# A change to a kernel

A Trainium2 kernel in raw Bass. Each change is traced through the code before it is run; then its result is given, and at the end why.

## The inputs

From the reference program:

~~~python
kernel_name = 'mk_adaln_ffn_d4_seqx_r4_4025f2'
~~~

The reference program's inputs, by name, type and shape:

~~~text
x: float32 [64, 64, 256]
fside_Bx1x1024x16_0: float32 [64, 1, 256, 16]
cond_1024: float32 [64, 256]
L0_cond_W: float32 [256, 256]
L0_cond_fc_bias: float32 [256]
L0_ffn_weight: float32 [256, 256]
L0_ffn_aux_weight1: float32 [256, 256]
L0_ffn_aux_weight2: float32 [256, 256]
L0_ffn_bias: float32 [256]
L1_cond_Wx: float32 [256, 1024]
L1_cond_Wh: float32 [256, 1024]
L1_cond_b: float32 [1024]
L1_ffn_W_r: float32 [256, 256]
L1_ffn_W_k: float32 [256, 256]
L1_ffn_W_v: float32 [256, 256]
L1_ffn_mu_r: float32 [256]
L1_ffn_mu_k: float32 [256]
L2_cond_Wx: float32 [256, 1024]
L2_cond_Wh: float32 [256, 1024]
L2_cond_b: float32 [1024]
L2_ffn_attn_mask: bool [1024, 1024]
L2_ffn_Wg: float32 [256, 16]
L2_ffn_Wq: float32 [16, 256, 64]
L2_ffn_bq: float32 [16, 64]
L2_ffn_Wkv: float32 [16, 256, 128]
L2_ffn_bkv: float32 [16, 128]
L2_ffn_Wo: float32 [16, 64, 256]
L2_ffn_bo: float32 [256]
L2_ffn_ln_g: float32 [256]
L2_ffn_ln_b: float32 [256]
L3_cond_W: float32 [256, 512]
L3_cond_b: float32 [256]
L3_cond_alpha: float32 [256]
L3_ffn_w_gate: float32 [1024, 256]
L3_ffn_w_up: float32 [1024, 256]
L3_ffn_w_down: float32 [256, 1024]
~~~

## The kernel

This version passes the check below. Parts that the changes do not touch are left out, as marked.

~~~python
from contextlib import ExitStack
import concourse.bass as bass
from concourse import mybir
F32 = mybir.dt.float32
F16 = mybir.dt.float16
BF16 = mybir.dt.bfloat16
U32 = mybir.dt.uint32
ACT = mybir.ActivationFunctionType
ALU = mybir.AluOpType
AX = mybir.AxisListType.X
P = 128
N = 64
T = 64
D = 256
KB = D // P
TOK = N * T
# ... lines 17 to 21 left out
CT = 4
CC = CT * N
NC = T // CT
HS = 64.0
WS = 256.0
NH = 16
CAP = N // NH
DH = 64
NT = TOK // P
INNER = 1024
# ... lines 32 to 37 left out
NVEC = 50
NCON = 220
def build(nc, a, out):
    with ExitStack() as ctx:
# ... lines 42 to 45 left out
        res = sb("res", [P, KB, TOK])
        h1 = sb("h1", [P, KB, T + 1, N])
        h2 = sb("h2", [P, KB, T, N])
        area_w = sb("area_w", [P, 3 * KB * G4])
        area_h = sb("area_h", [P, 4 * KB * G4], F16)
        area_x = sb("area_x", [P, 4 * CT * G4 * N // P])
        area_s = sb("area_s", [P, 7 * KB * D + 3584])
        def view(area, at, *shape):
            n = 1
            for x in shape:
                n *= x
            v = area[:, at:at + n]
            if len(shape) == 1:
                return v
            names = "abcde"[:len(shape)]
            return v.rearrange(f"p ({' '.join(names)}) -> p {' '.join(names)}",
                               **{m: x for m, x in zip(names[:-1], shape)})
# ... lines 63 to 100 left out
        vec = sb("vec", [P, NVEC])
# ... lines 102 to 106 left out
        cmask, inhalf, offhalf = con[:, 200:204], con[:, 204:206], con[:, 206:208]
        pmagic, nmagic = con[:, 208:209], con[:, 209:210]
        pround, nround = con[:, 210:211], con[:, 211:212]
        own_time = con[:, 212:220]
# ... lines 111 to 136 left out
        bank = [ctx.enter_context(nc.psum_tensor(f"bank{j}", [P, 512], F32)) for j in range(8)]
        ld = {k: sem(f"loaded_{k}") for k in ("small", "wd", "w0", "w1", "wx0", "wx1", "wh0", "wh1")}
        ldg = [sem(f"loaded_group{g}") for g in range(NG)]
        S = {}
        def sg(name):
            if name not in S:
                S[name] = sem(name)
            return S[name]
# ... lines 145 to 151 left out
        BO, LNG, LNB, B3, ALPHA, BQ, BK = 24, 26, 28, 30, 32, 34, 42
# ... lines 153 to 219 left out
        def l0_dve(dve):
# ... lines 221 to 238 left out
            def add_row(g):
                for j in range(KB):
# ... lines 241 to 243 left out
                    dve.tensor_tensor(ypre[:, j, :].rearrange("p (t n) -> p t n", n=GN),
                                      bank[3 + 3 * j][:].rearrange("p (t n) -> p t n", n=GN),
                                      cb[:, j, g * GN:(g + 1) * GN].unsqueeze(1).to_broadcast([P, T, GN]),
                                      ALU.add).then_inc(sg("y_added"), 1)
# ... lines 248 to 290 left out
        def l0_act(act):
            act.preload_act_table(ACT.Gelu)
            sums = [2]
            def junk_free():
                act.wait_ge(sg("abs"), sums[0])
# ... lines 296 to 310 left out
            def beside(g):
                if g == 0:
                    act.wait_ge(sg("init"), 7)
                    act.activation(muabs[:, 0:4], vec[:, MUR:MUR + 4], ACT.Abs).then_inc(sg("abs"), 1)
# ... lines 315 to 358 left out
        def mix_bound(dve):
            dve.wait_ge(sg("abs"), 2)
            dve.tensor_tensor(bcol, muabs[:, 0:4], muabs[:, 4:8], ALU.add).then_inc(sg("bound"), 1)
            dve.wait_ge(sg("bound"), 1)
            dve.tensor_reduce(one(bd, MU), bcol, AX, ALU.max).then_inc(sg("bound"), 1)
        def key_bound(dve):
# ... lines 365 to 367 left out
            dve.tensor_reduce(one(bd, KQ), kbound, AX, ALU.max).then_inc(sg("bound"), 1)
            dve.tensor_tensor(kbsq, kbound, kbound, ALU.mult).then_inc(sg("bound"), 1)
        def sum_bounds(dve):
            dve.wait_ge(sg("bound_ps"), 2)
            dve.tensor_reduce(one(bd, VB), bank[7][:, 2:4], AX, ALU.max).then_inc(sg("bound"), 1)
            dve.wait_ge(sg("abs"), ABS_ALL)
            dve.tensor_reduce(one(bd, X1), xsum, AX, ALU.add).then_inc(sg("bound"), 1)
            dve.wait_ge(sg("bound"), 7)
            dve.tensor_scalar(one(bd, X1), one(bd, X1), 1.0, None, ALU.add).then_inc(sg("bound"), 1)
# ... lines 377 to 424 left out
        def split_high(act, name, p):
# ... lines 426 to 428 left out
            act.activation(hi, raw_, ACT.Identity, scale=s).then_inc(sg("split_hi"), 1)
        def split_low(dve, name, p):
            dve.wait_ge(sg("split_hi"), split_at(name, p))
            raw_, hi, lo, s = piece(name, p)
            dve.scalar_tensor_tensor(lo, raw_, s, hi, ALU.mult, ALU.subtract).then_inc(sg("split_lo"), 1)
        def f_high(act, j):
            act.activation(fwh[:, j], wsm[:, 4 + j], ACT.Identity, scale=s_fw[j]).then_inc(sg("split_hi"), 1)
# ... lines 436 to 439 left out
        def bias_tile(dve, l):
            for b0, b1, half in ((0, 2, 1), (2, 4, 0), (4, 8, 1)):
                dve.tensor_scalar(biasp[l][:, b0:b1, :], vec[:, GB[l] + b0:GB[l] + b1].unsqueeze(2)
                                  .to_broadcast([P, b1 - b0, N]), s_bias[half][l], None, ALU.mult)\
                   .then_inc(sg("bias"), 1)
# ... lines 445 to 449 left out
        def seed(act, l):
            def put(s):
                act.copy(gbank(l, s)[:], biasp[l].rearrange("p b n -> p (b n)")).then_inc(sg(f"seed{l}"), 1)
            return put
        def first_seeds(act, l):
            act.wait_ge(sg("bias"), 3 * l + 3)
# ... lines 456 to 458 left out
        def state_high(act):
            act.wait_ge(sg("bound"), SCALES)
            for l in range(2):
                act.activation(shi[l][:], cond[:], ACT.Identity, scale=s_cond).then_inc(sg("split_hi"), 1)
# ... lines 463 to 508 left out
        def wave_pe(pe):
# ... lines 510 to 516 left out
            def x_part(l, c, s):
                t = CT * c + s
                pe.wait_ge(sg(f"seed{l}"), t + 1)
                if s == 0:
                    pe.wait_ge(sg(("x1_split", "x2_split")[l]), c + 1)
# ... lines 522 to 578 left out
        def wave_act(act):
# ... lines 580 to 589 left out
            def tanh_cell(l, c, s):
                t = CT * c + s
                act.wait_ge(sg(f"cell{l}"), t + 1)
                act.activation(tc[l][:], cel[l][:], ACT.Tanh, scale=0.5).then_inc(sg(f"tanhC{l}"), 1)
# ... lines 594 to 605 left out
            def key_square(c):
# ... lines 607 to 609 left out
                act.copy(flat3(ksh[:, 0]), flat3(ksq)).then_inc(sg("f_high"), 1)
            def inner(q, s, l):
                st = stages(q)
                f = st["F"]
                if f is not None:
                    if (s, l) == (0, 0):
                        mix_high("k", f)
                    if (s, l) == (1, 0):
                        act.wait_ge(sg("f_done"), 3 * f + F_AT["k"])
                        act.activation(flat3(kact), bank[1][:], ACT.Relu, scale=s_relu).then_inc(sg("k_relu"), 1)
# ... lines 620 to 622 left out
                    if (s, l) == (2, 0):
                        act.wait_ge(sg("f_done"), 3 * f + F_AT["r"])
                        act.activation(flat3(rg), bank[0][:], ACT.Tanh, scale=s_rt).then_inc(sg("r_tanh"), 1)
# ... lines 626 to 655 left out
        def wave_dve(dve):
            def x_low(l, c):
                high, split = (("x1_high", "x1_split"), ("x2_high", "x2_split"))[l]
                dve.wait_ge(sg(high), c + 1)
                dve.scalar_tensor_tensor(buf((xs, x2s)[l], c, 1), tokens(c), s_x[l], buf((xs, x2s)[l], c, 0),
                                         ALU.mult, ALU.subtract).then_inc(sg(split), 1)
            def cell(l, c, s):
# ... lines 663 to 665 left out
                dve.scalar_tensor_tensor(mi[l], g[:, 0:2, :], 1.0, g[:, 2:4, :], ALU.add, ALU.mult)\
                   .then_inc(sg(f"own{l}"), 1)
                dve.wait_ge(sg(f"tanhB{l}"), t + 1)
                dve.scalar_tensor_tensor(mf[l], g[:, 4:6, :], 1.0, cel[l][:], ALU.add, ALU.mult)\
                   .then_inc(sg(f"own{l}"), 1)
                dve.wait_ge(sg(f"own{l}"), 2 * t + 2)
                dve.scalar_tensor_tensor(cel[l][:], mf[l], 0.5, mi[l], ALU.mult, ALU.add)\
                   .then_inc(sg(f"cell{l}"), 1)
            def state(l, c, s):
# ... lines 675 to 679 left out
                dve.scalar_tensor_tensor(ht, g[:, 6:8, :].rearrange("p k (a n) -> p k a n", a=1), 1.0, as4(tc[l]),
                                         ALU.add, ALU.mult).then_inc(sg(f"state{l}"), 1)
# ... lines 682 to 688 left out
            def difference(c):
                if not first(c):
                    dve.wait_ge(sg("state0"), CT * (c + 1))
                dve.tensor_tensor(dms.rearrange("p k (t n) -> p k t n", n=N), h1[:, :, bass.ds(CT * c + 1, CT), :],
                                  h1[:, :, bass.ds(CT * c, CT), :], ALU.subtract).then_inc(sg("diff"), 1)
            def mix(name, c, k):
# ... lines 695 to 697 left out
                dve.scalar_tensor_tensor(xmix[j][:, k, :], dms[:, k, :], vec[:, m + k:m + k + 1],
                                         step_tokens(k, CT * c), ALU.mult, ALU.add).then_inc(sg("mixed"), 1)
            def mix_low(name, c):
                j = "rk".index(name)
                dve.wait_ge(sg("f_high"), 3 * c + F_AT[name])
                dve.scalar_tensor_tensor(flat3(xmh[:, j, 1]), flat3(xmix[j]), s_mix, flat3(xmh[:, j, 0]),
                                         ALU.mult, ALU.subtract).then_inc(sg("f_low"), 1)
# ... lines 705 to 713 left out
            def residual(c):
                dve.wait_ge(sg("v_gated"), c + 1)
                dve.scalar_tensor_tensor(tokens(c), vg, s_v, tokens(c), ALU.mult, ALU.add).then_inc(sg("x2_done"), 1)
# ... lines 717 to 769 left out
        htok = h1[:].rearrange("p k t n -> p (k t n)")[:, 0:NT * D].rearrange("p (u d) -> p u d", d=D)
        wqkv = view(area_w, 0, NH, KB, 3 * DH)
        wo = area_h[:].bitcast(F32)[:, 0:NH // 2 * D].rearrange("p (m d) -> p m d", m=NH // 2)
        hgt = view(area_x, 0, KB, NT * P)
        aot = hgt
        gtb = view(area_s, 0, NT, 2, N)
        prep = view(area_s, 4096, NT, NH, CAP)
        bv = view(area_s, 4096, NH // 2, 2, DH)
        HG = NH // 4
        pblk = [view(area_s, 5120 + 512 * j, 4 * HG, 8, CAP) for j in range(2)]
        pt = [view(area_s, 6144 + 256 * j, 256) for j in range(2)]
        att = [view(area_s, 6656 + 64 * j, 4 * HG, CAP) for j in range(2)]
        lgs = view(area_x, 3072, NT, NH)
        m8, i8 = view(area_x, 3584, NT, 8), view(area_x, 3840, NT, 8).bitcast(U32)
        f8, s8 = view(area_x, 7168, NT, 8), view(area_x, 7424, NT, 8)
        lmax, lsum, lrec, sel = (tiny[:, 32 * j:32 * j + 32] for j in range(4))
        sel2 = tiny[:, 176:192].rearrange("p (u j) -> p u j", j=2)
        amax, asum, arec = ([tiny[0:32, 192 + 12 * j + at:196 + 12 * j + at] for j in range(2)] for at in (0, 4, 8))
        area_q = h2[:].rearrange("p k t n -> p (k t n)")
        qk = view(area_q, 0, NH // 2, 2, NT * P // NH)
        vt = view(area_q, 4096, NH // 2, 2, 2, DH)
        gbt = [view(area_q, 6144 + 256 * j, 2, P) for j in range(4)]
        avt = view(area_q, 6144, NH // 2, NT * P // NH)
        aok = [view(area_q, 6144 + D * j, D) for j in range(4)]
# ... lines 794 to 817 left out
        def back(dve, g):
            dve.wait_ge(sg("yn_t"), g + 1)
            for k in range(KB):
                o = res[:, k, CC * g:CC * (g + 1)]
                dve.scalar_tensor_tensor(o, bank[TURN_BANK[g]][:, k * CC:(k + 1) * CC], vec[:, LNG + k:LNG + k + 1], o,
                                         ALU.mult, ALU.add).then_inc(sg("x3_done"), 1)
        def z_high(act, g):
            act.wait_ge(sg("x3_done"), KB * (g + 1))
            z = slice(CC * g, CC * (g + 1))
            act.activation(zsp[:, 0, :, z], res[:, :, z], ACT.Identity, scale=s_z).then_inc(sg("z_hi"), 1)
# ... lines 828 to 835 left out
        NP_ = NH // 2
        def l2_loads(sp):
            sp.wait_ge(sg("x_parts1"), NC)
            sp.dma_start(wqkv, a["wqkv"]).then_inc(sg("ld_wqkv"), 16)
            sp.wait_ge(sg("gates1"), T)
            sp.dma_start(wo, a["wo"]).then_inc(sg("ld_wo"), 16)
            sp.wait_ge(sg("pt_done"), NT // 2)
# ... lines 843 to 856 left out
        def chosen_turn(pe, d):
            if d < 2:
                pe.wait_ge(sg("tanhB0"), T)
            else:
                pe.wait_ge(sg("topk"), 1 + 25 * (d - 2) + 16)
            pe.wait_ge(sg("prep"), d + 1)
            for t in range(4):
                q = 4 * d + t
                pe.transpose(bank[4 + d % 2][:, t * P:(t + 1) * P], prep[:, 2 * q:2 * q + 2], ident)\
                  .then_inc(sg("pt_done"), 1)
        def expo(act, d):
            act.wait_ge(sg("lg_shift"), d + 1)
            act.activation(lgs[:, 8 * d:8 * d + 8], lgs[:, 8 * d:8 * d + 8], ACT.Exp, scale=0.5)\
               .then_inc(sg("act_out"), 1)
        def shift(dve, d):
            e = slice(8 * d, 8 * d + 8)
            b4 = bank[3][:, 0:8 * NH].rearrange("p (i h) -> p i h", h=NH)
            dve.wait_ge(sg("lg_ps"), d + 1)
            dve.tensor_reduce(lmax[:, e], b4, AX, ALU.max).then_inc(sg("lmax"), 1)
            dve.wait_ge(sg("lmax"), d + 1)
            dve.tensor_tensor(lgs[:, e], b4, lmax[:, e].unsqueeze(2).to_broadcast([P, 8, NH]), ALU.subtract)\
               .then_inc(sg("lg_shift"), 1)
        def soft(dve, d):
            e = slice(8 * d, 8 * d + 8)
            dve.wait_ge(sg("act_out"), d + 1)
            dve.tensor_reduce(lsum[:, e], lgs[:, e], AX, ALU.add).then_inc(sg("lsum"), 1)
            dve.wait_ge(sg("lsum"), 2 * d + 1)
            dve.reciprocal(lrec[:, e], lsum[:, e]).then_inc(sg("lsum"), 1)
            dve.wait_ge(sg("lsum"), 2 * d + 2)
            dve.tensor_tensor(prep[:, e], lgs[:, e].unsqueeze(3).to_broadcast([P, 8, NH, CAP]),
                              lrec[:, e].unsqueeze(2).unsqueeze(3).to_broadcast([P, 8, NH, CAP]), ALU.mult)\
               .then_inc(sg("prep"), 1)
        def empty(dve, d):
            dve.memset(f8, -1000.0).then_inc(sg("topk"), 1)
        def vals(u):
            return bank[4 + u // 8 % 2][:, (u % 8) * N:(u % 8 + 1) * N]
        def largest_probs(dve, d):
            dve.wait_ge(sg("pt_done"), 4 * d + 4)
            for u in range(8 * d, 8 * d + 8):
                dve.max(m8[:, u, :], vals(u)).then_inc(sg("topk"), 1)
        def indices(dve, d):
            for u in range(8 * d, 8 * d + 8):
                dve.wait_ge(sg("topk"), 1 + 25 * d + u % 8 + 1)
                dve.max_index(i8[:, u, :], m8[:, u, :], vals(u)).then_inc(sg("topk"), 1)
        def chosen(dve, d):
            e = slice(8 * d, 8 * d + 8)
            dve.wait_ge(sg("topk"), 1 + 25 * d + 16)
            dve.tensor_scalar(f8[:, e, 0:CAP], i8[:, e, 0:CAP], -1.0, None, ALU.mult).then_inc(sg("topk"), 1)
            dve.wait_ge(sg("topk"), 1 + 25 * d + 17)
            for u in range(8 * d, 8 * d + 8):
                dve.max(s8[:, u, :], f8[:, u, :]).then_inc(sg("topk"), 1)
            dve.wait_ge(sg("topk"), 1 + 25 * d + 25)
            dve.tensor_tensor(f8[:, e, 0:CAP], s8[:, e, 0:CAP], cmask.unsqueeze(1).to_broadcast([P, 8, CAP]),
                              ALU.mult).then_inc(sg("dv"), 1)
            dve.wait_ge(sg("dv"), 4 * d + 1)
            dve.tensor_reduce(sel[:, e], f8[:, e, 0:CAP], AX, ALU.add).then_inc(sg("dv"), 1)
            dve.wait_ge(sg("dv"), 4 * d + 2)
            for j in range(2):
                dve.tensor_scalar(sel2[:, :, j], sel[:, e], inhalf[:, j:j + 1], offhalf[:, j:j + 1], ALU.mult, ALU.add)\
                   .then_inc(sg("dv"), 1)
# ... lines 917 to 932 stand in the diff
            else:
                pe.wait_ge(sg("k_relu"), NC)
                pe.wait_ge(sg("v_gated"), NC)
            if g + 1 > NC - 2:
# ... lines 937 to 943 left out
        def turn_copy(act, g):
            if g == 0:
                act.wait_ge(sg("mixed"), 2 * KB * NC)
            act.wait_ge(sg("htok_t"), g + 1)
            act.mul(htok[:, 2 * g:2 * g + 2, :].rearrange("p u d -> p (u d)"), bank[g % 3][:], 0.5)\
               .then_inc(sg("htok"), 1)
        def l2_pe(pe):
# ... lines 951 to 955 left out
            for g in range(NT // 2):
                if g == 0:
                    pe.wait_ge(sg("htok"), NT // 2)
# ... lines 959 to 965 left out
                mm.then_inc(sg("gb_turned"), 1)
                if g >= 1:
                    gather(pe, g - 1)
# ... lines 969 to 975 stand in the diff
            score_products(pe, 0)
# ... lines 977 to 999 stand in the diff
                        pe.wait_ge(sg("aok"), u - 3)
                    for k in range(KB):
                        mm = pe.transpose(bank[4 + u % 4][:, k * P:(k + 1) * P], aot[:, k, u * P:(u + 1) * P], ident)
# ... lines 1003 to 1007 left out
                        pe.wait_ge(sg("y"), v - 3)
                    pe.matmul(bank[v % 4][:, 0:D], gtb[:, v], aok[v % 4], start=True, stop=True)\
                      .then_inc(sg("y_ps"), 1)
# ... lines 1011 to 1017 stand in the diff
            for x in range(2):
                for j in range(2):
                    h = 2 * m + j
# ... lines 1021 to 1025 left out
            if m >= 4 and m % 2 == 0:
                pe.wait_ge(sg("vt"), m // 2 - 1)
            for hf in range(2):
                for j in range(2):
                    h = 2 * m + j
                    for s in range(2):
                        for k in range(KB):
                            mm = pe.matmul(bank[2 + m // 2 % 2][64 * s:64 * s + 64,
                                                               256 * (m % 2) + 128 * hf + 64 * j:][:, 0:DH],
                                           chosen_tokens(k, h, 128 * hf + 64 * s, 64), wqkv[:, h, k, 2 * DH:3 * DH],
                                           start=(k == 0), stop=(k == KB - 1))
# ... lines 1037 to 1043 stand in the diff
            if G:
                pe.wait_ge(sg("pblk"), 1)
            for hf in range(2):
                for m in range(HG):
                    for r in range(4):
                        for j in range(2):
                            e = slice(P * hf + 32 * r, P * hf + 32 * r + 32)
                            at = 32 * (HG * hf + m)
# ... lines 1052 to 1055 left out
        def scores_turned(pe, G):
            pe.wait_ge(sg("att"), 4 * G + 4)
            for hf in range(2):
                mm = pe.transpose(bank[0][0:32, P * hf:P * hf + P],
                                  att[G][:, 2 * HG * hf:2 * HG * (hf + 1)].rearrange("p a c -> p (a c)"), ident)
            mm.then_inc(sg("att_t"), 1)
        def weights_turned(pe, G):
            pe.wait_ge(sg("pt"), 5 * G + 5)
            for hf in range(2):
# ... lines 1065 to 1072 stand in the diff
                    for j in range(2):
                        for r in range(4):
                            e = slice(32 * r, 32 * r + 32)
                            at = 256 * G + 32 * (2 * m + hf)
                            mm = pe.matmul(bank[4 + r][64 * j:64 * j + 64, at:at + 32], vt[e, HG * G + m, hf, j, :],
                                           pblk[G][e, pair_block(G, hf, m, j)].rearrange("p t c -> p (t c)"),
                                           start=True, stop=True)
# ... lines 1080 to 1093 stand in the diff
                        mm = pe.matmul(out_bank(m, j)[64 * s:64 * s + 64, 256 * k:256 * k + 256],
                                       wo[64 * j:64 * j + 64, m, k * P + 64 * s:k * P + 64 * s + 64],
                                       avt[64 * j:64 * j + 64, m], start=True, stop=True)
            mm.then_inc(sg("ao_ps"), 1)
        def gather(pe, g):
            pe.wait_ge(sg("gb_copied"), g + 1)
            if g >= 2:
# ... lines 1101 to 1109 stand in the diff
                turn_copy(act, g)
            expo(act, 3)
            for g in range(EARLY_TURN + 4, NT // 2):
                turn_copy(act, g)
            for g in range(NT // 2):
# ... lines 1115 to 1141 stand in the diff
                    act.wait_ge(sg("y_ps"), u - 3)
                act.copy(aok[u % 4], bank[4 + u % 4][:, 0:D]).then_inc(sg("aok"), 1)
                if u in (1, 4, 7):
# ... lines 1145 to 1151 left out
            act.wait_ge(sg("moments"), 2 * NT + 3)
            for g in range(FIRST):
                normed(act, g)
# ... lines 1155 to 1160 stand in the diff
            act.activation(qk[:, m, 1], bank[4 + m % 4][:, 256:512], ACT.Identity, bias=vec[:, BK + m:BK + m + 1])\
               .then_inc(sg("qk_act"), 1)
        def projected_dve(dve, m):
            dve.wait_ge(sg("qk_ps"), m + 1)
            dve.tensor_scalar(qk[:, m, 0], bank[4 + m % 4][:, 0:256], vec[:, BQ + m:BQ + m + 1], None, ALU.add)
            dve.tensor_scalar(qk[:, m, 1], bank[4 + m % 4][:, 256:512], vec[:, BK + m:BK + m + 1], None, ALU.add)\
               .then_inc(sg("qk_dve"), 1)
        def values(dve, a_):
            if a_ == 0:
                dve.wait_ge(sg("ld_bv"), 16)
            dve.wait_ge(sg("v_ps"), a_ + 1)
            dve.tensor_tensor(vt[:, 2 * a_:2 * a_ + 2], bank[2 + a_ % 2][:].rearrange("p (m f j d) -> p m f j d", m=2, f=2, j=2),
                              bv[:, 2 * a_:2 * a_ + 2].unsqueeze(2).to_broadcast([P, 2, 2, 2, DH]), ALU.add)\
# ... lines 1174 to 1192 stand in the diff
            dve.tensor_reduce(amax[G], o.rearrange("p t c -> p c t"), AX, ALU.max).then_inc(sg("pt"), 1)
            dve.wait_ge(sg("pt"), 5 * G + 1)
            dve.tensor_tensor(pt[G][0:32].rearrange("p (t c) -> p t c", c=CAP), o,
                              amax[G].unsqueeze(1).to_broadcast([32, N, CAP]), ALU.subtract).then_inc(sg("pt"), 1)
        def expo_scores(act, G):
            act.wait_ge(sg("pt"), 5 * G + 2)
            act.activation(pt[G][0:32], pt[G][0:32], ACT.Exp, scale=DH ** -0.5).then_inc(sg("act_out"), 1)
        def weights(dve, G):
            dve.wait_ge(sg("act_out"), 5 + G)
            e = pt[G][0:32].rearrange("p (t c) -> p t c", c=CAP)
            dve.tensor_reduce(asum[G], e.rearrange("p t c -> p c t"), AX, ALU.add).then_inc(sg("pt"), 1)
            dve.wait_ge(sg("pt"), 5 * G + 3)
            dve.reciprocal(arec[G], asum[G]).then_inc(sg("pt"), 1)
            dve.wait_ge(sg("pt"), 5 * G + 4)
# ... lines 1207 to 1216 stand in the diff
        def weighted_copy(act, G, r):
            act.wait_ge(sg("av_ps"), G + 1)
            o, i = weighted_to(G, r)
            act.copy(o, i).then_inc(sg("avt_act"), 1)
        def weighted_copy_dve(dve, G, r):
# ... lines 1222 to 1239 stand in the diff
            largest_probs(dve, 2)
            soft(dve, 3)
            indices(dve, 2)
            chosen(dve, 2)
# ... lines 1244 to 1252 stand in the diff
            projected_dve(dve, 3)
# ... lines 1254 to 1278 stand in the diff
                if u == 11:
                    quant_weights(dve)
                if u in (16, 19, 22):
                    quant_clip(dve, (u - 16) // 3)
                dve.wait_ge(sg("y_ps"), u + 1)
                dve.tensor_tensor(htok[:, u], bank[u % 4][:, 0:D], htok[:, u], ALU.add).then_inc(sg("y"), 1)
                if u >= 1:
                    dve.wait_ge(sg("y"), u)
                    dve.bn_stats(stats[:, u - 1], htok[:, u - 1]).then_inc(sg("moments"), 1)
            dve.wait_ge(sg("y"), NT)
            dve.bn_stats(stats[:, NT - 1], htok[:, NT - 1]).then_inc(sg("moments"), 1)
# ... lines 1290 to 1293 left out
            dve.tensor_scalar(rstd, mv[:, :, 1], EPS_LN, None, ALU.add).then_inc(sg("moments"), 1)
# ... lines 1295 to 1298 left out
            dve.wait_ge(sg("res_b"), KB)
            for g in range(FIRST):
                back(dve, g)
# ... lines 1302 to 1311 stand in the diff
        tg3, gz, hl, pre4 = (view(area_x, 512 + 128 * j, KB, N) for j in range(4))
        def narrow(dt, area, at, words, *shape):
            return view(area, at, words).bitcast(dt).rearrange("p (a b) -> p a b", b=shape[-1])\
                if len(shape) == 2 else view(area, at, words).bitcast(dt)
        shi3, slo3 = narrow(F16, area_x, 1024, 64, KB, N), narrow(F16, area_x, 1088, 64, KB, N)
# ... lines 1317 to 1322 left out
        gsc, usc = view(area_x, 1856, 2), view(area_x, 1858, 2)
        sg_ = [view(area_x, 2048 + 512 * j, 512) for j in range(2)]
        u2 = [view(area_x, 3072 + 1024 * j, INNER) for j in range(2)]
        aq = [view(area_x, 5120 + 1024 * j, INNER) for j in range(2)]
        aqt = [narrow(BF16, area_s, 4608 + 512 * j, 512, IB, P) for j in range(2)]
# ... lines 1328 to 1336 stand in the diff
        wsum, winv, wscale = wst[:, 0:3], wst[:, 3:6], wst[:, 6:9]
        winvo, ceps, c127 = (wst[:, j:j + 1] for j in (9, 10, 11))
        ginv = wst[:, 12:13]
        bias3 = [narrow(F16, area_s, 4096 + 64 * j, 64, KB, N) for j in range(2)]
        wzhi, wzlo = (narrow(F16, area_s, 5632 + 256 * j, 256, KB, D) for j in range(2))
        zsp = half_words(area_q, 0, 2 * KB * TOK // 2, 2, KB, TOK)
# ... lines 1343 to 1345 left out
        leakt = cond2
        bankh = [bank[j][:].bitcast(F16) for j in range(8)]
        def l3_loads(sp):
# ... lines 1349 to 1355 stand in the diff
            with sp.Fori(0, NT // 2) as c:
                sp.wait_ge(sg("x4"), 2 * c + 2)
                sp.dma_start(out[:, :, bass.ds(c * 2 * P, 2 * P)], res[:, :, bass.ds(c * 2 * P, 2 * P)])\
                  .then_inc(sg("stored"), 16)
            sp.wait_ge(sg("stored"), 16 * (NT // 2))
        def w3_prepare(dve):
            dve.wait_ge(sg("ld_w3"), 32)
            for j, v in enumerate((w3h.rearrange("p k m -> p (k m)"), w3z.rearrange("p k m -> p (k m)"),
                                   vec[:, B3:B3 + KB])):
                dve.tensor_reduce(mx[:, j:j + 1], v, AX, ALU.max, apply_absolute_value=True).then_inc(sg("wpmax"), 1)
        def w3_split(dve):
# ... lines 1367 to 1395 left out
            dve.tensor_scalar(leak[:], vec[:, ALPHA:ALPHA + KB], -1.0, 1.0, ALU.mult, ALU.add).then_inc(sg("w3_own"), 1)
# ... lines 1397 to 1400 left out
        def quant_sum(act, j):
# ... lines 1402 to 1404 left out
            act.activation(wjunk, raw[j], ACT.Abs, accum_out=wsum[:, j:j + 1]).then_inc(sg("wsum"), 1)
        def quant_weights(dve):
            dve.wait_ge(sg("wsum_all"), 1)
            dve.tensor_scalar(winv, wsum, 1.0 / (D * INNER), EPS_Q, ALU.mult, ALU.max).then_inc(sg("wst"), 1)
# ... lines 1409 to 1422 left out
        def quant_store(act, j):
            act.wait_ge(sg("ao_ps"), NP_)
            act.wait_ge(sg("wq_clip"), j + 1)
            act.activation(wq_[j], raw[j], ACT.Identity, bias=nmagic).then_inc(sg("wq"), 1)
# ... lines 1427 to 1441 left out
        def l3_pe(pe):
            sums = lambda b, s: bank[s][:, b * N:(b + 1) * N]
# ... lines 1444 to 1552 left out
        def l3_act(act):
# ... lines 1554 to 1588 left out
            def slot(i, par=None):
# ... lines 1590 to 1600 left out
                if c is not None:
                    act.wait_ge(sg("f2_t"), c + 1)
                    act.activation(xqt.rearrange("p k m -> p (k m)"), bankh[0][:, 2 * P:4 * P], ACT.Identity,
                                   bias=nround).then_inc(sg("xqt"), 1)
# ... lines 1605 to 1634 left out
        def l3_dve(dve):
# ... lines 1636 to 1641 left out
            def mix_leak(t):
                dve.wait_ge(sg("pre4"), 2 * t + 1)
                dve.wait_ge(sg("hl"), t + 1)
                dve.scalar_tensor_tensor(pre4, gz, 0.5, hl, ALU.mult, ALU.add).then_inc(sg("pre4"), 1)
# ... lines 1646 to 1654 left out
            def largest(u, par):
                dve.wait_ge(sg("u2"), 2 * u + 2)
                dve.tensor_reduce(qmax, u2[par], AX, ALU.max, apply_absolute_value=True).then_inc(sg("q_own"), 1)
# ... lines 1658 to 1663 left out
            def slot(i, par=None):
# ... lines 1665 to 1703 left out
                if f is not None:
                    dve.wait_ge(sg("f1_own"), 3 * f + 3)
                    dve.tensor_scalar(xq[1 - par], bank[2][:, 0:D], kr, ROUND, ALU.mult, ALU.add).then_inc(sg("xq"), 1)
# ... lines 1707 to 1726 left out
        def l3_pool(pool):
# ... lines 1728 to 1731 left out
            pool.partition_all_reduce(wsum, wsum, P, bass.bass_isa.ReduceOp.add).then_inc(sg("wsum_all"), 1)
# ... lines 1733 to 1746 left out
        def _(sp):
            for tile, name in ((vec, "vec"), (con, "con"), (cond, "cond"), (wg, "wg")):
                sp.dma_start(tile[:], a[name]).then_inc(ld["small"], 16)
            def group(g):
                sp.dma_start(xin[:, g], a["xt"][:, g]).then_inc(ldg[g], 16)
                sp.dma_start(area_x[:, 0:4096].rearrange("p (v y) -> p v y", v=2)[:, :, g * D:(g + 1) * D],
                             a["low"][:, g]).then_inc(ldg[g], 16)
            def raw_weight(name):
                sp.dma_start(rawv[name], a[name]).then_inc(ld[name], 16)
            group(0)
            sp.dma_start(wsm[:, 0:1], a["wsm"][:, 0:1]).then_inc(ld["wd"], 16)
            sp.dma_start(wsm[:, 1:4], a["wsm"][:, 1:4]).then_inc(ld["w0"], 16)
            group(1)
            group(2)
            sp.dma_start(wsm[:, 4:7], a["wsm"][:, 4:7]).then_inc(ld["w1"], 16)
# ... lines 1762 to 1799 left out
def blocks(np, w):
# ... lines 1801 to 1806 left out
        np.eye(P, dtype=np.float32),
# ... lines 1808 to 1856 left out
~~~

## The check

Each version is built for the chip and then run in the instruction-level simulator with its race detector on. The run must end, and the outputs must be finite and agree with the reference within bounds. A version can fail by a data race, a semaphore race, a deadlock, NaN or inf, wrong values, a read of memory that it has not written, or a refusal by the build. The simulator fills memory that was never written with NaN and refuses most reads of bytes that still belong to an earlier tile.

## Change 1, to the kernel above

~~~diff
--- before.py
+++ after.py
@@ -917,16 +917,22 @@
             dve.wait_ge(sg("dv"), 4 * d + 4)
             dve.tensor_tensor(gtb[:, e], negiota.unsqueeze(1).unsqueeze(2).to_broadcast([P, 8, 2, N]),
                               sel2.unsqueeze(3).to_broadcast([P, 8, 2, N]), ALU.is_equal).then_inc(sg("gt_built"), 1)
-        def on_act(g):
-            return g < 6 or g % 2 == 1
-        def gathered(eng, g):
+        def hg_bank(g, t):
+            return bank[(2, 6)[g % 2] + t]
+        def on_act(g, t):
+            return g < 6 or t == 0
+        def gathered(eng, g, t):
             eng.wait_ge(sg("hg_ps"), g + 1)
-            (eng.copy if on_act(g) else eng.tensor_copy)(
-                hgt[:, :, 2 * g * P:(2 * g + 2) * P], bank[2 + g % 2][:].rearrange("p (k x) -> p k x", k=KB))\
-                .then_inc(sg("hg_act" if on_act(g) else "hg_dve"), 1)
+            o = hgt.rearrange("p k (h t u c) -> p t k h u c", h=NH, t=2, c=CAP)[:, t, :, :, 2 * g:2 * g + 2, :]
+            o = o.rearrange("p k h u c -> p k h (u c)")
+            i = hg_bank(g, t)[:, 0:256].rearrange("p (k h x) -> p k h x", k=KB, h=NH)
+            (eng.copy if on_act(g, t) else eng.tensor_copy)(o, i)\
+                .then_inc(sg("hg_act" if on_act(g, t) else "hg_dve"), 1)
         def gathered_upto(pe, g):
-            n = len([x for x in range(g + 1) if on_act(x) == on_act(g)])
-            pe.wait_ge(sg("hg_act" if on_act(g) else "hg_dve"), n)
+            done = [on_act(x, t) for x in range(g + 1) for t in range(2)]
+            pe.wait_ge(sg("hg_act"), done.count(True))
+            if g >= 6:
+                pe.wait_ge(sg("hg_dve"), done.count(False))
         def turn(pe, g):
             if g >= 3:
                 pe.wait_ge(sg("htok"), g - 2)
@@ -969,7 +975,6 @@
             gather(pe, NT // 2 - 1)
             pe.wait_ge(sg("ld_wqkv"), 16)
             gathered_upto(pe, NT // 2 - 1)
-            gathered_upto(pe, NT // 2 - 2)
             pe.wait_ge(sg("gt_built"), 4)
             for m in range(4):
                 project(pe, m)
@@ -977,23 +982,23 @@
             project(pe, 4)
             scores_turned(pe, 0)
             project(pe, 5)
+            weights_turned(pe, 0)
             project(pe, 6)
-            weights_turned(pe, 0)
             project(pe, 7)
             score_products(pe, 1)
             pe.wait_ge(sg("ld_wo"), 16)
             weighted(pe, 0)
+            scores_turned(pe, 1)
             outputs(pe, 0)
-            scores_turned(pe, 1)
             outputs(pe, 1)
+            weights_turned(pe, 1)
             outputs(pe, 2)
-            weights_turned(pe, 1)
+            weighted(pe, 1)
             outputs(pe, 3)
-            weighted(pe, 1)
             for m in range(4, NP_):
                 outputs(pe, m)
-            pe.wait_ge(sg("ao_act"), NP_)
-            pe.wait_ge(sg("ao_dve"), NP_)
+            pe.wait_ge(sg("ao_act"), emptied(NP_ - 1, True))
+            pe.wait_ge(sg("ao_dve"), emptied(NP_ - 1, False))
             for u in range(NT + 2):
                 if u < NT:
                     if u >= 4:
@@ -1011,7 +1016,7 @@
             for g in range(FIRST):
                 turned(pe, g)
         def chosen_tokens(k, h, at, n):
-            return hgt[:, k, h + NH * at:h + NH * (at + n):NH] if at + n < NT * P // NH else hgt[:, k, h + NH * at::NH]
+            return hgt[:, k, 256 * h + at:256 * h + at + n]
         def project(pe, m):
             if m >= 4:
                 pe.wait_ge(sg("qk_dve" if m % 2 else "qk_act"), (m - 4) // 2 + 1)
@@ -1037,7 +1042,7 @@
             if m % 2:
                 mm.then_inc(sg("v_ps"), 1)
         def pair_block(G, hf, m, j):
-            return (2 * hf + j) * HG + m
+            return (2 * j + hf) * HG + m
         def score_products(pe, G):
             pe.wait_ge(sg("qk_act"), 2 * G + 2)
             pe.wait_ge(sg("qk_dve"), 2 * G + 2)
@@ -1065,8 +1070,7 @@
                 mm = pe.transpose(bank[1][:, 32 * hf:32 * hf + 32], pt[G][0:32, P * hf:P * hf + P], ident[0:32, 0:32])
             mm.then_inc(sg("pt_t"), 1)
         def weighted(pe, G):
-            if G == 0:
-                pe.wait_ge(sg("vt"), NP_ // 2)
+            pe.wait_ge(sg("vt"), NP_ // 4 * (G + 1))
             pe.wait_ge(sg("pblk"), G + 1)
             for hf in range(2):
                 for m in range(HG):
@@ -1080,14 +1084,21 @@
             mm.then_inc(sg("av_ps"), 1)
         def out_bank(m, j):
             return bank[(2 if m < HG or m % 2 else 0) + j]
+        def emptied(m, on_act):
+            return sum(1 for x in range(m + 1) for j in range(2) if (j == 0 or x < 2) == on_act)
         def outputs(pe, m):
-            if m % HG == 0:
-                pe.wait_ge(sg("avt_act"), 2 * (m // HG) + 2)
-                pe.wait_ge(sg("avt_dve"), 2 * (m // HG) + 2)
+            if m == 0:
+                pe.wait_ge(sg("vt"), NP_ // 2)
+                pe.wait_ge(sg("avt_act"), 4)
+            if m == HG:
+                pe.wait_ge(sg("avt_act"), 6)
+                pe.wait_ge(sg("avt_dve"), 2)
+                pe.wait_ge(sg("pblk"), 2)
             if m >= 1:
-                old = m - 1 if m <= HG else m - 2
-                pe.wait_ge(sg("ao_act"), old + 1)
-                pe.wait_ge(sg("ao_dve"), old + 1)
+                old = m - 1 if m < HG else m - 2
+                pe.wait_ge(sg("ao_act"), emptied(old, True))
+                if old >= 2:
+                    pe.wait_ge(sg("ao_dve"), emptied(old, False))
             for k in range(KB):
                 for s in range(2):
                     for j in range(2):
@@ -1101,9 +1112,13 @@
                 gathered_upto(pe, g - 2)
             for k in range(KB):
                 for s in range(2):
-                    mm = pe.matmul(bank[2 + g % 2][:, (2 * k + s) * P:(2 * k + s + 1) * P],
-                                   htok[:, 2 * g + s, k * P:(k + 1) * P], gbt[g % 4][:, s, :],
-                                   start=True, stop=True)
+                    for d in range(2):
+                        for t in range(2):
+                            e = slice(64 * t, 64 * t + 64)
+                            o = hg_bank(g, t)[64 * d:64 * d + 64, 0:256]
+                            mm = pe.matmul(o.rearrange("p (k h s c) -> p k s h c", k=KB, h=NH, s=2)[:, k, s],
+                                           htok[e, 2 * g + s, k * P + 64 * d:k * P + 64 * d + 64],
+                                           gbt[g % 4][e, s, e].rearrange("p (h c) -> p h c", h=NH), start=True, stop=True)
             mm.then_inc(sg("hg_ps"), 1)
         def l2_act(act):
             for g in range(EARLY_TURN, EARLY_TURN + 4):
@@ -1115,27 +1130,30 @@
                 act.wait_ge(sg("gb_turned"), g + 1)
                 if g >= 4:
                     act.wait_ge(sg("hg_ps"), g - 3)
-                act.copy(gbt[g % 4].rearrange("p s (t c h) -> p (s t) h c", t=2, h=NH),
-                         bank[g % 2][:, 0:2 * P].rearrange("p (t h c) -> p t h c", h=NH, c=CAP))\
+                act.copy(gbt[g % 4].rearrange("p s n -> p (s n)"), bank[g % 2][:, 0:2 * P])\
                    .then_inc(sg("gb_copied"), 1)
-                if g >= 1 and on_act(g - 1):
-                    gathered(act, g - 1)
-            gathered(act, NT // 2 - 1)
-            for m in (0, 2, 4):
-                projected(act, m)
+                for t in range(2):
+                    if g >= 1 and on_act(g - 1, t):
+                        gathered(act, g - 1, t)
+            gathered(act, NT // 2 - 1, 0)
+            projected(act, 0)
+            residual_bias(act, 0)
+            projected(act, 2)
+            projected(act, 4)
             expo_scores(act, 0)
             projected(act, 6)
-            for r in range(2):
+            residual_bias(act, 1)
+            for r in range(4):
                 weighted_copy(act, 0, r)
-            ao_out(act, 0)
-            ao_out(act, 1)
             expo_scores(act, 1)
-            ao_out(act, 2)
-            ao_out(act, 3)
+            for m in range(2):
+                for j in range(2):
+                    ao_out(act, m, j)
+            ao_out(act, 2, 0)
             for r in range(2):
                 weighted_copy(act, 1, r)
-            for m in range(HG, NP_):
-                ao_out(act, m)
+            for m in range(3, NP_):
+                ao_out(act, m, 0)
             for u in range(NT):
                 act.wait_ge(sg("ao_t"), u + 1)
                 if u >= 4:
@@ -1155,6 +1173,10 @@
             act.wait_ge(sg("w3_own"), W3_OWN)
             for g in range(2):
                 z_high(act, g)
+        def residual_bias(act, k):
+            if k == 0:
+                act.wait_ge(sg("x2_split"), NC)
+            act.activation(res[:, k, :], res[:, k, :], ACT.Identity, bias=vec[:, LNB + k:LNB + k + 1])               .then_inc(sg("res_b"), 1)
         def projected(act, m):
             act.wait_ge(sg("qk_ps"), m + 1)
             act.activation(qk[:, m, 0], bank[4 + m % 4][:, 0:256], ACT.Identity, bias=vec[:, BQ + m:BQ + m + 1])
@@ -1174,19 +1196,15 @@
                .then_inc(sg("vt"), 1)
         def own_scores(dve, G):
             dve.wait_ge(sg("score_ps"), G + 1)
-            blocks = [pblk[G].rearrange("p (f j m) t c -> p j f m t c", f=2, j=2)[:, j] for j in range(2)]
-            sums = [att[G].rearrange("p (f j m) c -> p j f m c", f=2, j=2)[:, j] for j in range(2)]
+            own = own_time.unsqueeze(1).unsqueeze(3).to_broadcast([P, 2 * HG, 8, CAP])
+            sums = att[G].rearrange("p (f j m) c -> p j f m c", f=2, j=2)
             for j in range(2):
-                for hf in range(2):
-                    i = dve.tensor_tensor(blocks[j][:, hf],
-                                          bank[j][:, P * hf:P * hf + P].rearrange("p (m t c) -> p m t c", t=8, c=CAP),
-                                          own_time.unsqueeze(1).unsqueeze(3).to_broadcast([P, HG, 8, CAP]), ALU.mult)
-                i.then_inc(sg("att"), 1)
+                dve.tensor_tensor(pblk[G][:, 2 * HG * j:2 * HG * (j + 1)],
+                                  bank[j][:, 0:256].rearrange("p (a t c) -> p a t c", t=8, c=CAP), own, ALU.mult)                   .then_inc(sg("att"), 1)
             for j in range(2):
                 dve.wait_ge(sg("att"), 4 * G + 1 + j)
-                for hf in range(2):
-                    i = dve.tensor_reduce(sums[j][:, hf], blocks[j][:, hf].rearrange("p m t c -> p m c t"), AX, ALU.add)
-                i.then_inc(sg("att"), 1)
+                dve.tensor_reduce(sums[:, j], pblk[G][:, 2 * HG * j:2 * HG * (j + 1)]
+                                  .rearrange("p (f m) t c -> p f m c t", f=2), AX, ALU.add).then_inc(sg("att"), 1)
         def shifted_scores(dve, G):
             dve.wait_ge(sg("att_t"), G + 1)
             o = bank[0][0:32, 0:256].rearrange("p (t c) -> p t c", c=CAP)
@@ -1207,10 +1225,14 @@
             dve.tensor_tensor(e, e, arec[G].unsqueeze(1).to_broadcast([32, N, CAP]), ALU.mult).then_inc(sg("pt"), 1)
         def blocks_of_weights(dve, G):
             dve.wait_ge(sg("pt_t"), G + 1)
-            dve.tensor_tensor(pblk[G], bank[1][:, 0:64].rearrange("p (a c) -> p a c", c=CAP).unsqueeze(2)
-                              .to_broadcast([P, 4 * HG, 8, CAP]),
-                              own_time.unsqueeze(1).unsqueeze(3).to_broadcast([P, 4 * HG, 8, CAP]), ALU.mult)\
-               .then_inc(sg("pblk"), 1)
+            own = own_time.unsqueeze(1).unsqueeze(3).to_broadcast([P, HG, 8, CAP])
+            u = bank[1][:, 0:64].rearrange("p (f j m c) -> p f j m c", f=2, j=2, c=CAP)
+            for j in range(2):
+                for hf in range(2):
+                    at = pair_block(G, hf, 0, j)
+                    i = dve.tensor_tensor(pblk[G][:, at:at + HG], u[:, hf, j].unsqueeze(2).to_broadcast([P, HG, 8, CAP]),
+                                          own, ALU.mult)
+            i.then_inc(sg("pblk"), 1)
         def weighted_to(G, r):
             return (avt[:, HG * G:HG * G + HG].rearrange("p m (f r x) -> p r m f x", f=2, r=4)[:, r],
                     bank[4 + r][:, 256 * G:256 * G + 256].rearrange("p (m f x) -> p m f x", m=HG, f=2))
@@ -1222,18 +1244,20 @@
             dve.wait_ge(sg("av_ps"), G + 1)
             o, i = weighted_to(G, r)
             dve.tensor_copy(o, i).then_inc(sg("avt_dve"), 1)
-        def ao_out(act, m):
+        def ao_out(act, m, j):
             act.wait_ge(sg("ao_ps"), m + 1)
             for k in range(KB):
-                i = act.activation(aot[:, k].rearrange("p (t m j c) -> p m j t c", m=NP_, j=2, c=CAP)[:, m, 0],
-                                   out_bank(m, 0)[:, 256 * k:256 * k + 256].rearrange("p (t c) -> p t c", c=CAP),
+                i = act.activation(aot[:, k].rearrange("p (u f m j c) -> p m j f u c", f=2, m=NP_, j=2, c=CAP)[:, m, j],
+                                   out_bank(m, j)[:, 256 * k:256 * k + 256].rearrange("p (f u c) -> p f u c", f=2, c=CAP),
                                    ACT.Identity, bias=vec[:, BO + k:BO + k + 1])
             i.then_inc(sg("ao_act"), 1)
         def ao_out_dve(dve, m):
             dve.wait_ge(sg("ao_ps"), m + 1)
-            dve.tensor_tensor(aot.rearrange("p k (t m j c) -> p m j k t c", m=NP_, j=2, c=CAP)[:, m, 1],
-                              out_bank(m, 1)[:].rearrange("p (k t c) -> p k t c", k=KB, c=CAP),
-                              vec[:, BO:BO + KB].unsqueeze(2).unsqueeze(3).to_broadcast([P, KB, N, CAP]), ALU.add)               .then_inc(sg("ao_dve"), 1)
+            for k in range(KB):
+                i = dve.tensor_scalar(aot[:, k].rearrange("p (u f m j c) -> p m j f u c", f=2, m=NP_, j=2, c=CAP)[:, m, 1],
+                                      out_bank(m, 1)[:, 256 * k:256 * k + 256].rearrange("p (f u c) -> p f u c", f=2, c=CAP),
+                                      vec[:, BO + k:BO + k + 1], None, ALU.add)
+            i.then_inc(sg("ao_dve"), 1)
         def l2_dve(dve):
             chosen(dve, 1)
             shift(dve, 3)
@@ -1244,9 +1268,8 @@
             largest_probs(dve, 3)
             indices(dve, 3)
             chosen(dve, 3)
-            for g in range(NT // 2):
-                if not on_act(g):
-                    gathered(dve, g)
+            for g in range(6, NT // 2):
+                gathered(dve, g, 1)
             w3_prepare(dve)
             projected_dve(dve, 1)
             values(dve, 0)
@@ -1254,25 +1277,20 @@
             own_scores(dve, 0)
             values(dve, 1)
             shifted_scores(dve, 0)
+            weights(dve, 0)
             projected_dve(dve, 5)
             values(dve, 2)
-            weights(dve, 0)
             blocks_of_weights(dve, 0)
             projected_dve(dve, 7)
             values(dve, 3)
             own_scores(dve, 1)
-            for r in range(2, 4):
-                weighted_copy_dve(dve, 0, r)
             shifted_scores(dve, 1)
-            ao_out_dve(dve, 0)
             weights(dve, 1)
-            ao_out_dve(dve, 1)
             blocks_of_weights(dve, 1)
             ao_out_dve(dve, 2)
-            ao_out_dve(dve, 3)
             for r in range(2, 4):
                 weighted_copy_dve(dve, 1, r)
-            for m in range(HG, NP_):
+            for m in range(3, NP_):
                 ao_out_dve(dve, m)
             w3_split(dve)
             for u in range(NT):
@@ -1302,10 +1320,7 @@
                 if g in (3, 4):
                     z_low(dve, g - 3)
         def l2_pool(pool):
-            pool.wait_ge(sg("x2_split"), NC)
-            for k in range(KB):
-                pool.tensor_scalar(res[:, k, :], res[:, k, :], vec[:, LNB + k:LNB + k + 1], None, ALU.add)\
-                    .then_inc(sg("res_b"), 1)
+            return
         LAG = dict(F1=1, F2=2, U=3, Q=4, A=5, F3=6, X4=7)
         DEEP = max(LAG.values()) + max(LAG.values()) % 2
         h3 = [view(area_x, 256 * j, KB, 2, N) for j in range(2)]
@@ -1328,9 +1343,9 @@
         ot = [view(area_s, 6144 + 256 * j, D) for j in range(2)]
         w3h, w3z = (g0[j][:].rearrange("p b n -> p (b n)").rearrange("p (k m) -> p k m", k=KB) for j in range(2))
         w3hi, w3lo = (narrow(F16, area_s, 6656 + 256 * j, 256, KB, D) for j in range(2))
-        raw = [view(area_q, KB * INNER * j, KB * INNER) for j in range(3)]
-        wjunk = area_h[:].bitcast(F32)[:, 0:KB * INNER]
-        wq_ = [view(area_w, 1024 * j, 1024).bitcast(BF16) for j in range(3)]
+        raw = [view(area_w, KB * INNER * j, KB * INNER) for j in range(3)]
+        wjunk = area_h[:].bitcast(F32)[:, KB * INNER:2 * KB * INNER]
+        wq_ = [area_h[:, 2048 * (j + 1):2048 * (j + 2)].bitcast(BF16) for j in range(3)]
         wgq, wuq = (wq_[j].rearrange("p (k m) -> p k m", k=KB) for j in range(2))
         wdq = wq_[2].rearrange("p (b m) -> p b m", b=IB)
         wst = sb("wst", [P, 15])
@@ -1349,7 +1364,7 @@
             for j in range(2):
                 sp.dma_start((w3h, w3z)[j], a["w3"][:, j]).then_inc(sg("ld_w3"), 16)
         def l3_raw_loads(sp):
-            sp.wait_ge(sg("av_ps"), 2)
+            sp.wait_ge(sg("v_ps"), NP_ // 2)
             for j, n in enumerate(("wgate", "wup", "wdown")):
                 sp.dma_start(raw[j].rearrange("p (k m) -> p k m", m=a[n].shape[2]), a[n]).then_inc(sg("ld_raw"), 16)
         def l3_store(sp):
~~~

### Trace

1. The diff in order, no judgement.
- Gather helpers: `hg_bank(g, t)` is banks 2, 3 (even g) or 6, 7 (odd g). `on_act`, `gathered` and `gathered_upto` take a half t. `hgt` is now laid out as `(h t u c)`.
- `l2_pe`: one `gathered_upto` dropped; `weights_turned`, `scores_turned` and `weighted` move; final waits use `emptied`.
- `chosen_tokens` is contiguous; `pair_block` is reordered; `weighted` and `outputs` get new waits.
- `gather`: 64-row by 64-column matmuls, two per bank half.
- `l2_act`: plain `gbt` copy, new gathered calls, `residual_bias`, four `weighted_copy(0)`, `ao_out` with j.
- `own_scores`, `blocks_of_weights`, `ao_out`, `ao_out_dve`: new shapes.
- `l2_dve`: reordered, with gathers `range(6, 16)` half 1. `l2_pool` is emptied.
- `raw` goes to `area_w`; `wjunk` and `wq_` go to `area_h`; raw loads wait for `v_ps`.

2. Gather counts. NT = 32, so g runs 0..15. ACT takes both halves for g = 0..5 (12 increments) and half 0 for 6..15 (10), so `hg_act` ends at 22. DVE takes half 1 for 6..15, so `hg_dve` ends at 10. `gathered_upto(15)` waits for 22 and 10. At g = 8, `gathered_upto(6)` waits for 13 and 1. The ACT loop covers g - 1 = 0..14, and `gathered(act, NT // 2 - 1, 0)` the last. Counts close.

3. Does gather 0, which now writes bank 3 as well as 2, collide with `shift(dve, 3)` reading `bank[3]`? PE waits `pe.wait_ge(sg("htok"), NT // 2)` first. ACT issues `expo(act, 3)` before the later turn copies, and `expo` waits for `lg_shift` 4. ScalarE is a strict FIFO, so `htok` 16 follows that read. Closed. Odd g uses banks 6 and 7, whose earlier users are partly in left-out lines.

4. Do the two row tiles of one gather collide? Half t = 0 reads partitions 0..63, t = 1 reads 64..127: different row tiles. The Trainium skill's PSUM page forbids different row tiles in one bank at once; here t also picks the bank, so each bank sees a single row tile. d picks output partitions 0 or 64. Closed by `o = hg_bank(g, t)[64 * d:64 * d + 64, 0:256]`.

5. Which bytes does the new `hgt` store touch? `hgt = view(area_x, 0, KB, NT * P)` is 8192 words. Word index is 4096k + 256h + 128t + 4u + c, with u = 2g, 2g + 1, so gather g writes eight words at 256h + 128t + 8g for every h and k. Before, it wrote the block 256g..256g + 255 in each k.
The same area holds `lgs` at 3072, `m8` at 3584, `i8` at 3840, `f8` at 7168 and `s8` at 7424. In the old layout 3072..4095 is g = 12..15, and 7168..7679 is k = 1, g = 12, 13: only gathers of the last quarter touched them. In the new layout every gather does:
- h = 12, 13, k = 0 hit `lgs`;
- h = 14, k = 0 hits `m8` at 3584 + 128t + 8g, which is `m8[16t + g]`;
- h = 15, k = 0 hits `i8[16t + g]`;
- h = 12, k = 1 hits `f8[16t + g]`; h = 13, k = 1 hits `s8[16t + g]`.

6. Are those scratch tiles dead by then? Take g = 0, t = 1: ACT writes `m8[16]`, `i8[16]`, `f8[16]`, `s8[16]`. Tile 16 belongs to d = 2. DVE's order is `chosen(dve, 1)`, `shift(dve, 3)`, then `largest_probs(dve, 2)`, `soft(dve, 3)`, `indices(dve, 2)`, `chosen(dve, 2)`, and the same for d = 3. `indices(2)` reads `m8[16]` and writes `i8[16]`; `chosen(2)` reads `i8[16:24]` and writes `f8` and `s8`.
ACT's store waits only for `hg_ps` 1. That comes after gather 0 on PE, which needs `htok` 16, `gb_copied` 1 and, before that, the turned `gtb` tiles 0 and 1. Those tiles come from `chosen(0)`. From step 3, `htok` 16 reaches back to `shift(3)`, which precedes `largest_probs(2)` on DVE, so it does not cover `indices(2)` or `chosen(2)`.

7. Could another printed wait cover it? `chosen_turn(3)`, if issued before the loop, waits for `prep` 4, i.e. `soft(3)`; `indices(2)` still comes after. `pe.wait_ge(sg("gt_built"), 4)` stands after the last gather, too late for g = 0. The wait before each `gtb` transpose is in lines 959 to 965, which are left out. Data need alone asks for `gt_built` 1 for g = 0..3, 2 for 4..7, and 3 for 8..11. No printed line makes gather 0 follow all four.
A middle trip: g = 8, t = 1 writes `m8[24]`, `i8[24]`, `f8[24]` (d = 3), needing only `chosen(2)`; here the half-1 copy is DVE's, behind `chosen(3)`'s own waits on `topk` and `dv`, so that one is not concurrent. But ACT's both-half copies for g = 0..5 hit tiles 16..21, with `indices(2)` and `chosen(2)` possibly still running on DVE. Finding: unordered ACT writes against DVE reads and writes, on the printed waits. The overlap harms both ways, since DVE's `f8`/`s8` stores can also land over gathered tokens.

8. Remaining places, briefly. Attention order: ACT's `expo_scores(1)` needs `pt` 7, from `shifted_scores(1)`, which needs `att_t` 2; PE issues `scores_turned(1)` before `outputs(0)`. `outputs(0)` needs `avt_act` 4, from the four `weighted_copy(0)` ahead of `expo_scores(1)`. `weights_turned(1)` needs `pt` 10, from `weights(1)` after `act_out` 6. No cycle appears.

9. `outputs`: m = 4 uses banks 0 and 1 and waits for `pblk` 2, hence the last reads of bank 1, and of bank 0 earlier on DVE. m = 5 returns to banks 2 and 3, with old = 3. `emptied(3, True)` is 6, and ACT emits 2 + 2 + 1 + 1 by then; `emptied(3, False)` is 2. Final totals are 10 and 6, which match.

10. Late weights. `raw` fills 3 × 2048 = 6144 words of `area_w`, which held `wqkv` (16 × 2 × 192 = 6144). `v_ps` 4 is the last projection's increment, so reads are over. `wjunk` takes words 2048..4095 of `area_h`; `wo` ends at 2048. `wq_[0]` overlaps the upper half of `wo`, and `quant_store` waits for `ao_ps` 8. `residual_bias` waits for `x2_split` NC and gives the two `res_b` increments that `dve.wait_ge(sg("res_b"), KB)` needs. These hold.

11. Weighing. Counts, banks and the attention order close; the new strided store into `area_x` does not. It spreads each early gather over the top-k scratch still used for d = 2. The left-out `gt_built` wait could order it only by demanding far more than its tiles need; the old split, with DVE taking gathers only from g = 6, points against that. The forecast is a data race between ACT's `gathered` and DVE's `indices` and `chosen`; wrong values would be its consequence.

Verdict before the run: it fails with a data race (chance of passing: 10 in 100).

### Result

The version failed with a data race.

~~~text
RaceCondition: Single-core race (core 0)
WRITE(area_x) without proper synchronization with prior op READ(area_x) which is DVE instruction #1160, but this WRITE is only synchronized with DVE instructions through #1159.
Prior Instruction I-10189 : DVE MaxIndex wait:S[topk]>=52 out=[dt.uint32@area_x_set+3968:[[8192, 128], [1, 8]]] in=[dt.float32@area_x_set+3712:[[8192, 128], [1, 8]], dt.float32@bank4_set:[[512, 128], [1, 64]]]  update:S[topk]++1
Current Instruction I-8283 : ACT TensorCopy wait:S[hg_ps]>=1 out=[dt.float32@area_x_set+128:[[8192, 128], [256, 32], [1, 8]]] in=[dt.float32@bank3_set:[[512, 128], [1, 256]]]  update:S[hg_act]++1
~~~

## Trying a fix

Steps 5 to 7 found this. The prior `MaxIndex` is `indices(2)` at u = 16 (`topk` 52, `i8[16]` at 3968, `m8[16]` at 3712); the current ACT copy is g = 0, t = 1. ACT must wait for `gt_built` 4 before its first gathered store.

~~~diff
--- before.py
+++ after.py
@@ -1133,4 +1133,6 @@
                 act.copy(gbt[g % 4].rearrange("p s n -> p (s n)"), bank[g % 2][:, 0:2 * P])\
                    .then_inc(sg("gb_copied"), 1)
+                if g == 1:
+                    act.wait_ge(sg("gt_built"), 4)
                 for t in range(2):
                     if g >= 1 and on_act(g - 1, t):
~~~

The fourth `gt_built` ends `chosen(3)`, after every top-k use of the scratch; queue order behind that wait covers ACT's later stores, and `chosen(3)`'s own waits on `topk` and `dv` cover `gathered(dve, g, 1)`. A deadlock would need `chosen_turn(3)` behind the first gathers. Synchronization through #1159, likely the last `soft(3)` product, suggests that its `prep` 4 wait already precedes gather 0. Counts and space stay the same. Left-out users of banks 6 and 7 or a later hidden race are the remaining risk. Chance of passing: 82 in 100.

The patched version passed the check.

The run confirms that ordering ACT's stores after DVE's scratch use cures the fault; the patched version was not run on a chip. "ACT must wait for `gt_built` 4" is too strong. ACT's half-1 stores reach scratch tiles 16 to 21, so 3 would do by the printed addresses. The patch gives up overlap of early gathers with `chosen(3)`. Placing `chosen_turn(3)` before the loop was a guess; the pass excludes only the feared deadlock.

## Why change 1 failed

A write must be ordered after the earlier read of the same words; the rule comes from the code and the message. The same scratch views stood in the passing kernel. There a gather wrote words 256g to 256g + 255 per k, so only g = 12..15 reached the scratch. These multiply by `gtb` tiles 24..31, which `chosen(dve, 3)` builds; the wait on them is likely in a left-out line. A chip could be harmed too, since the Trainium skill's architecture page calls unsynchronized access to one memory by two engines a real hazard.

The trace in hindsight. Steps 5 to 7 decided it and hold on this point. Step 1 is false in "two per bank half": the k, s, d, t loops give 16 matmuls per gather, four in each 64-partition half of each bank. Step 1 is also false in saying that `gathered_upto` takes a half t: it is still `gathered_upto(pe, g)` and counts both halves itself. Its `wjunk` does not go to `area_h` either: it was already there, and only its offset changes. Step 6 says that the same order follows for d = 3, but the code has no `soft` between `largest_probs(dve, 3)` and `indices(dve, 3)`; the finding does not rest on that.

Step 7 rested on left-out lines for the wait before the `gtb` transposes; the first result settles that it does not cover `indices(2)`. Its remark that `prep` 4 would order only through `soft(3)` likely explains #1159. Step 3 left earlier users of banks 6 and 7 open; the patched version, which leaves the bank choice alone, likely settles that, for the simulator only.

To carry over. When a store's layout changes inside an area shared with scratch, recompute which words each iteration writes, and check that its waits, or earlier waits or explicit drains in its engine's queue, put it after the last read or write of every scratch tile it now reaches.
